# A change to a kernel

A Trainium2 kernel in raw Bass. Each change is traced through the code before it is run; then its result is given, and at the end why.

## The inputs

From the reference program:

~~~python
kernel_name = 'mk_sandwich_d1_jaxref_r8_1482c4'
_drawn_inputs = setup_inputs
def setup_inputs(seed: int=0):
    np.random.seed(seed)
    _w = jnp.asarray
    def _L0_attn_setup():
        import jax, jax.numpy as jnp
        import numpy as np
        B, N, E = (2, 256, 256)
        H, D = (16, 128)
        BASE = 10000.0
        def rope(t, offset=0):
            d = t.shape[-1]
            pos = jnp.arange(t.shape[1], dtype=jnp.float32) + offset
            inv = BASE ** (-jnp.arange(0, d, 2, dtype=jnp.float32) / d)
            ang = pos[:, None] * inv[None, :]
            cos = jnp.cos(ang)[None, :, None, :]
            sin = jnp.sin(ang)[None, :, None, :]
            t1, t2 = (t[..., :d // 2], t[..., d // 2:])
            return jnp.concatenate([t1 * cos - t2 * sin, t2 * cos + t1 * sin], axis=-1)
        key = jax.random.key(seed)
        ks = jax.random.split(key, 6)
        s = lambda k, shape, fan: jax.random.normal(k, shape, jnp.float32) / np.sqrt(fan)
        return {'x': jax.random.normal(ks[0], (B, N, E), jnp.float32), 'Wq': s(ks[1], (H * D, E), E), 'Wkv': s(ks[2], (2 * D, E), E), 'Wkvh': s(ks[3], (2 * H, E), E), 'Wg': s(ks[4], (2 * H, E), E), 'Wout': s(ks[5], (E, H * D), H * D)}
    _L0_attn_in = _L0_attn_setup()
    def _L0_ffn_setup():
        import jax, jax.numpy as jnp
        import numpy as np
        GROUP_SIZE = 64
        def ternary_quant(w_fp32, g=GROUP_SIZE):
            w = w_fp32.astype(jnp.bfloat16)
            w_g = w.reshape(-1, g)
            scale = jnp.clip(jnp.mean(jnp.abs(w_g), axis=-1, keepdims=True), 1e-08, None)
            q = jnp.clip(jnp.round(w_g / scale), -1, 1)
            w_hat = (q * scale).reshape(w.shape)
            return w + jax.lax.stop_gradient(w_hat - w)
        def rms_norm(x):
            eps = jnp.finfo(x.dtype).eps.astype(jnp.float32)
            xf = x.astype(jnp.float32)
            inv = jax.lax.rsqrt(jnp.mean(xf * xf, axis=-1, keepdims=True) + eps)
            return (xf * inv).astype(x.dtype)
        key = jax.random.key(seed)
        k1, k2, k3 = jax.random.split(key, 3)
        B, S, D = (2, 256, 256)
        H = 4 * D
        x = jax.random.normal(k1, (B, S, D), dtype=jnp.float32).astype(jnp.bfloat16)
        w_gate_up = jax.random.normal(k2, (2 * H, D), dtype=jnp.float32) * 0.02
        w_proj = jax.random.normal(k3, (D, H), dtype=jnp.float32) * 0.02
        return {'x': x, 'w_gate_up': w_gate_up, 'w_proj': w_proj}
    _L0_ffn_in = _L0_ffn_setup()
    _d = {'L0_attn_x': _L0_attn_in['x'], 'L0_attn_Wq': _L0_attn_in['Wq'], 'L0_attn_Wkv': _L0_attn_in['Wkv'], 'L0_attn_Wkvh': _L0_attn_in['Wkvh'], 'L0_attn_Wg': _L0_attn_in['Wg'], 'L0_attn_Wout': _L0_attn_in['Wout'], 'L0_ffn_w_gate_up': _L0_ffn_in['w_gate_up'], 'L0_ffn_w_proj': _L0_ffn_in['w_proj']}
    _x0 = _d['L0_attn_x']
    _d['L0_attn_x'] = jax.random.normal(jax.random.fold_in(jax.random.key(seed), 1), (16, 256, 256), dtype=_x0.dtype)
    del _x0
    return _d
def setup_inputs(seed=0):
    import zlib
    import numpy as np
    out = dict(_drawn_inputs(seed))
    spreads = {}
    factors = {}
    for name, (base, spread) in spreads.items():
        noise = np.random.default_rng([zlib.crc32(name.encode()), seed]).standard_normal(out[name].shape)
        drawn = base * np.exp(spread * noise) if base else spread * noise
        out[name] = jnp.asarray(drawn.astype(out[name].dtype))
    for name, factor in factors.items():
        out[name] = (out[name] * factor).astype(out[name].dtype)
    return out
~~~

## The kernel

This version passes the check below. Parts that the changes do not touch are left out, as marked.

~~~python
from contextlib import ExitStack
import numpy as np
import concourse.bass as bass
from concourse import mybir
F32 = mybir.dt.float32
F32R = mybir.dt.float32r
BF16 = mybir.dt.bfloat16
ACT = mybir.ActivationFunctionType
ALU = mybir.AluOpType
AX = mybir.AxisListType
P = 128
BATCH, N, E = 16, 256, 256
H, D = 16, 128
FF = 4 * E
GROUP = 64
# ... lines 16 to 21 left out
HP = 2
PAIRS = H // HP
STEPS = BATCH * PAIRS
FT = FF // P
MASKED = -1e30
ARENA = 15360
LAG = dict(project=0, cos=0, swap=0, key=0, rope=1, score=1, softmax=2, turn=3, value=4, out=5)
# ... lines 29 to 47 stand in the diff
ROWS_STEP = 1
KH_LEAD = 2
PLACE_DVE = {PAIRS - 6: 0, PAIRS - 4: 1, PAIRS - 2: 2, PAIRS: 3}
PLACE_POOL = {PAIRS: 4, PAIRS + 1: 5}
def sandwich_kernel(nc, x, wq, wkv, wkvh, wg, wout, wgu, wproj, rope, out):
    ctx = ExitStack()
    with ctx:
        def sb(name, shape, dt=F32):
            return ctx.enter_context(nc.sbuf_tensor(name, shape, dt))
        def sem(name):
            return ctx.enter_context(nc.semaphore(name))
        X = sb("X", [P, TILES, E])
        wq_hi = sb("wq_hi", [P, ET, H, D], F32R)
# ... lines 61 to 68 left out
        ident = sb("ident", [P, P])
        ident_bf = sb("ident_bf", [P, P], BF16)
        mask = sb("mask", [P, HP * P])
        ones = sb("ones", [P, 1])
# ... lines 73 to 89 left out
        def carve(*shape):
            n = int(np.prod(shape))
            a = arena[:, used[0]:used[0] + n]
            used[0] += n
            assert used[0] <= ARENA
            if len(shape) == 2:
                a = a.rearrange("p (a b) -> p a b", b=shape[1])
            return a
        rope_at = used[0]
        q_rot = [carve(HP, N) for _ in range(2)]
        q_cos = [carve(HP, N) for _ in range(2)]
        q_swap = [carve(HP, N) for _ in range(2)]
        kh_all = [carve(HP, N) for _ in range(4)]
        y_at = used[0]
        y_sb = carve(NT, E)
        y_norm = carve(NT, E)
        T_at = used[0]
        T = [carve(HP, 3 * P) for _ in range(2)]
        k_head = [carve(HP, N) for _ in range(2)]
        front_at_word = used[0]
        xn = carve(NT, E)
        k_cos, k_swap = carve(N), carve(N)
# ... lines 112 to 118 stand in the diff
        w_stage = carve(FF)
        w_words = [carve(FF // 2) for _ in range(4)]
        w_bf, w_signs, w_other, w_tern = (a.bitcast(BF16) for a in w_words)
        keys_at = used[0]
        keys = [carve(N) for _ in range(2)][::-1]
        carve(N)
        w_small = carve(64)
        small3 = carve(64)
        used[0] = y_at
        stage_kv = carve(2, E)
        stage_hg = carve(E)
# ... lines 130 to 141 left out
        w_sums = w_small[:, 0:16]
        w_half, w_scale, w_below = (w_small[:, i:i + 8].bitcast(BF16) for i in (16, 24, 32))
# ... lines 144 to 154 left out
        squares.append(carve(FT, N))
# ... lines 156 to 158 left out
        nmax = [small[:, 4 * i:4 * i + 4] for i in range(4)]
        rsum = [small[:, 16 + 4 * i:20 + 4 * i] for i in range(4)]
        rinv = [small[:, 96 + 8 * i:104 + 8 * i] for i in range(4)]
        ln1_stat = small[:, 48:60].rearrange("p (t a) -> p t a", a=6)
        ln1_agg = small[:, 60:64].rearrange("p (t a) -> p t a", a=2)
        ln1_rstd = small[:, 64:66]
        ln2_stat = small[:, 66:78].rearrange("p (t a) -> p t a", a=6)
        ln2_agg = small[:, 78:82].rearrange("p (t a) -> p t a", a=2)
        ln2_rstd = small[:, 82:84]
        gate_mark = small[:, 84:86]
        ln1_bias, ln2_bias = small[:, 86:88], small[:, 88:90]
        x2_stat = small3[:, 0:12].rearrange("p (t a) -> p t a", a=6)
        x2_agg = small3[:, 12:16].rearrange("p (t a) -> p t a", a=2)
        x2_rstd = small3[:, 16:18]
        z_stat = small3[:, 18:30].rearrange("p (t a) -> p t a", a=6)
# ... lines 174 to 178 left out
        minus_one = small3[:, 48:50]
        rows_dram = nc.dram_tensor("w_rows", [CHUNKS + 1, P, FF], F32, kind="Internal").ap()
        tern_dram = nc.dram_tensor("w_tern_t", [CHUNKS, P, FF // 2], F32, kind="Internal").ap()
        kh_dram = nc.dram_tensor("kh_rows", [BATCH, H, N], F32, kind="Internal").ap()
        psum = ctx.enter_context(nc.psum_tensor("psum", [P, 8, 512], F32))
        bank = [psum[:, i, :] for i in range(8)]
        Q_BANK, O_BANK, Y_BANK, F_BANK = bank[0], bank[5], bank[6], bank[7]
        S_BANK, PT_BANK = bank[1:3], bank[3:5]
        Z_BANK = [bank[4], bank[6]]
        heads = lambda ap, n: ap.rearrange("p (h n) -> p h n", n=n)
        consts = sem("consts")
        zeroed = sem("zeroed")
        tables_in = sem("tables_in")
        x_first, x_second, x_half, x_rest = (sem(f"x_{k}") for k in ("first", "second", "half", "rest"))
        w_in = {k: sem(f"w_in_{k}") for k in ("q0", "q1", "kv", "hg", "o")}
        w_turned, w_hi_done, w_lo_done = sem("w_turned"), sem("w_hi_done"), sem("w_lo_done")
        ln1_stats, ln1_aggr, ln1_eps, ln1_inv, ln1_biased, ln1_done = (
            sem(f"ln1_{k}") for k in ("stats", "aggr", "eps", "inv", "biased", "done"))
        xt_turned, xt_hi_done, xt_lo_done = sem("xt_turned"), sem("xt_hi_done"), sem("xt_lo_done")
        kg_ready, k_swapped, k_cos_done, k_sin_done, k_ready = (
            sem(k) for k in ("kg_ready", "k_swapped", "k_cos_done", "k_sin_done", "k_ready"))
        gate_exp, gate_one, decay_done, coef_done, kvw_done, cum_done = (
            sem(k) for k in ("gate_exp", "gate_one", "decay_done", "coef_done", "kvw_done", "cum_done"))
        v_ready, v_hi_done, v_lo_done, vh_turned, vh_copied = (
            sem(k) for k in ("v_ready", "v_hi_done", "v_lo_done", "vh_turned", "vh_copied"))
        kh_stored, kh_spread = sem("kh_stored"), sem("kh_spread")
        y_copied, ln2_stats, ln2_aggr, ln2_eps, ln2_inv, ln2_biased = (
            sem(k) for k in ("y_copied", "ln2_stats", "ln2_aggr", "ln2_eps", "ln2_inv", "ln2_biased"))
        ln2_done, x1_done = sem("ln2_done"), sem("x1_done")
        q_ready, q_swapped, q_cosined, q_sined, q_roped = (
            sem(k) for k in ("q_ready", "q_swapped", "q_cosined", "q_sined", "q_roped"))
        kh_in = [sem(f"kh_in{i}") for i in range(4)]
        k_scaled = sem("k_scaled")
        s_ready, s_max, p_exp, p_inv, p_ready = (
            sem(k) for k in ("s_ready", "s_max", "p_exp", "p_inv", "p_ready"))
        pt_ready, pt_hi_done, pt_lo_done, o_ready, o_hi_done, o_lo_done, y_added = (
            sem(k) for k in ("pt_ready", "pt_hi_done", "pt_lo_done", "o_ready", "o_hi_done", "o_lo_done", "y_added"))
        wt_rows, wt_in, wt_stored, wt_back = (sem(f"wt_{k}") for k in ("rows", "in", "stored", "back"))
        wt_cast, wt_summed, wt_scaled, wt_above, wt_compared, wt_decided, wt_signed, wt_changed, wt_done, wt_turned, wt_copied = (
            sem(f"wt_{k}") for k in ("cast", "summed", "scaled", "above", "compared", "decided", "signed", "changed", "done",
                                     "turned", "copied"))
        wgu_placed, wpr_placed = sem("wgu_placed"), sem("wpr_placed")
        x2_stats, x2_aggr, x2_eps, x2_neg, x2_inv, x2_biased, x2_norm, x2_turned, x2_hi_done, x2_lo_done = (
            sem(f"x2_{k}") for k in ("stats", "aggr", "eps", "neg", "inv", "biased", "norm", "turned", "hi_done",
                                     "lo_done"))
        gate_ready, up_ready, gate_silu, h_ready, h_squared, ht_hi_done, ht_lo_done = (
            sem(k) for k in ("gate_ready", "up_ready", "gate_silu", "h_ready", "h_squared", "ht_hi_done", "ht_lo_done"))
        h_added, h_summed, sum_ready, z_floored, z_ready = (
            sem(k) for k in ("h_added", "h_summed", "sum_ready", "z_floored", "z_ready"))
        z_stats, z_aggr, z_eps, z_neg, z_inv, z_biased, z_norm, res_done = (
            sem(k) for k in ("z_stats", "z_aggr", "z_eps", "z_neg", "z_inv", "z_biased", "z_norm", "res_done"))
        tile_done = sem("tile_done")
        stored = [sem(f"stored{i}") for i in range(2)]
# ... lines 232 to 240 left out
        def front_at(g0, s, stage):
            if g0 == 0 and FIRST.get(stage) == s:
                return PAIRS
            if g0 + 2 * PAIRS < STEPS and AHEAD.get(stage) == s:
                return g0 + 2 * PAIRS
            if 0 < g0 and g0 + PAIRS < STEPS and FRONT.get(stage) == s:
                return g0 + PAIRS
        def tail_at(g0, s, stage):
            if g0 == STEPS and TAIL_LAST[stage] == s:
                return g0 - PAIRS
            back = TAIL[stage] // PAIRS
            if TAIL[stage] % PAIRS == s and g0 >= (back + 1) * PAIRS and (g0 < STEPS or back):
                return g0 - (back + 1) * PAIRS
        def head_count(g, j):
            return g * HP + (j + 1)
        def chunk_at(g0, s, stage):
            at = g0 + s - PAIRS - WSTEP[stage]
            if at % ROUND == 0 and 0 <= at < CHUNKS * ROUND:
                return PAIRS + at
        def chunks_turned(c0):
            return min(CHUNKS, max(0, (c0 - PAIRS - ROUND) // ROUND))
        def chunks_done(c0, of=1):
            return (c0 + PAIRS) * of
# ... lines 264 to 317 left out
        def _(sp):
# ... lines 319 to 352 left out
            def batch(g0, par, steps):
                for s in range(steps):
# ... lines 355 to 374 left out
                    if c0 is not None:
                        rows = rows_flat[bass.ds(address(c0 * (P * FF // ROUND) + P * FF // 2), P * FF)]
# ... lines 377 to 379 left out
                    if c0 is not None:
                        rows = tern_flat[bass.ds(address(c0 * (P * FF // 2 // ROUND) - P * FF // 4), P * FF // 2)]
# ... lines 382 to 389 left out
            with sp.Fori(0, BATCH - 3, 2) as u:
                for i in range(2):
                    rows = out_rows[:, bass.ds(address((u + i) * NT), NT), :]
                    sp.wait_ge(res_done, u + i + 1)
                    sp.dma_start(rows, res[i]).then_inc(stored[i], 16)
# ... lines 395 to 402 left out
        def _(pool):
            nc.gpsimd.memset(minus_half[:, :], -0.5).then_inc(zeroed, 1)
            nc.gpsimd.memset(ident[:, :], 0.0).then_inc(zeroed, 1)
# ... lines 406 to 408 left out
            nc.gpsimd.memset(minus_one, -1.0).then_inc(zeroed, 1)
            pool.wait_ge(zeroed, 6)
            for m in (ident, ident_bf):
# ... lines 412 to 416 left out
            def invert_x(c0):
                pool.wait_ge(ln1_aggr, c0 + PAIRS)
                at_least(pool, ln1_done, c0)
                nc.gpsimd.tensor_tensor(ln1_rstd, ln1_agg[:, :, 1], eps[:, 0:1].to_broadcast([P, NT]), ALU.add)\
# ... lines 421 to 426 stand in the diff
            def key_rope(c0, par):
                pool.wait_ge(k_sin_done, c0 + PAIRS)
                pool.wait_ge(k_cos_done, c0 + PAIRS)
                at_least(pool, k_scaled, c0 - PAIRS)
                nc.gpsimd.tensor_tensor(keys[par], k_cos, k_swap, ALU.add).then_inc(k_ready, PAIRS)
            def invert_y(c0):
                pool.wait_ge(ln2_aggr, c0 + PAIRS)
                nc.gpsimd.tensor_tensor(ln2_rstd, ln2_agg[:, :, 1], eps[:, 0:1].to_broadcast([P, NT]), ALU.add)\
# ... lines 435 to 440 stand in the diff
                nc.gpsimd.tensor_tensor(xs, xs, y_norm, ALU.add).then_inc(x1_done, PAIRS)
            def queries_sin(g0, s):
                at = pair_at(g0, s, LAG["rope"])
                if at:
                    g, p, _ = at
                    swap, spread = q_swap[p % 2], sinq.unsqueeze(1).to_broadcast([P, HP, N])
                    pool.wait_ge(q_swapped, g + 1)
                    nc.gpsimd.tensor_tensor(swap, swap, spread, ALU.mult).then_inc(q_sined, 1)
            def queries_add(g0, s):
                at = pair_at(g0, s, LAG["rope"])
                if at:
# ... lines 452 to 455 left out
                    nc.gpsimd.tensor_tensor(q_rot[p % 2], q_cos[p % 2], q_swap[p % 2], ALU.add).then_inc(q_roped, 1)
            def scale_keys(g0, par, s):
                at = pair_at(g0, s, LAG["key"])
                if at:
# ... lines 460 to 464 left out
                    nc.gpsimd.tensor_tensor(k_head[p % 2], keys[par].unsqueeze(1).to_broadcast([P, HP, N]), kh_all[p % 4],
                                            ALU.mult).then_inc(k_scaled, 1)
            def normalise(g0, s):
                at = pair_at(g0, s, LAG["softmax"])
                if at:
                    g, p, _ = at
                    tb = T[p % 2].rearrange("p j (c m) -> p j c m", m=P)
# ... lines 472 to 477 stand in the diff
                nc.gpsimd.tensor_tensor(ht_lo[i][:, tiles, :], hid[i][:, tiles, :], ht_hi[i][:, tiles, :].bitcast(F32),
                                        ALU.subtract).then_inc(ht_lo_done, 1)
            def invert_x2(u):
                pool.wait_ge(x2_aggr, u * 2 * NT + 2 * NT)
                at_least(pool, x2_norm, u * NT)
                nc.gpsimd.tensor_tensor(x2_rstd, x2_agg[:, :, 1], eps[:, :].to_broadcast([P, NT]), ALU.add)\
                    .then_inc(x2_eps, 1)
                nc.gpsimd.tensor_tensor(x2_minus, x2_agg[:, :, 0], minus_one, ALU.mult).then_inc(x2_neg, 1)
# ... lines 486 to 489 left out
                nc.gpsimd.tensor_tensor(x2_bias, x2_minus, x2_rstd, ALU.mult).then_inc(x2_biased, 1)
            def invert_z(u, i):
# ... lines 492 to 494 left out
                nc.gpsimd.tensor_tensor(z_rstd, z_agg[:, :, 1], z_floor[i], ALU.add).then_inc(z_eps, 1)
                nc.gpsimd.tensor_tensor(z_minus, z_agg[:, :, 0], minus_one, ALU.mult).then_inc(z_neg, 1)
# ... lines 497 to 500 left out
                nc.gpsimd.tensor_tensor(z_bias, z_minus, z_rstd, ALU.mult).then_inc(z_biased, 1)
# ... lines 502 to 533 left out
            def batch(g0, par, steps):
                for s in range(steps):
# ... lines 536 to 540 left out
                    c0 = front_at(g0, s, "invert")
                    if c0 is not None:
                        invert_x(c0)
                    c0 = tail_at(g0, s, "invert")
                    if c0 is not None:
                        invert_y(c0)
                    c0 = front_at(g0, s, "key_sin")
                    if c0 is not None:
                        key_sin(c0)
                    c0 = front_at(g0, s, "key_rope")
                    if c0 is not None:
                        key_rope(c0, 1 - par)
# ... lines 553 to 558 stand in the diff
            pool.wait_ge(tables_in, 16)
            key_sin(0)
            key_rope(0, 0)
# ... lines 562 to 566 left out
        def _(pe):
            def three_passes(o, pairs_hi_lo, start=True, stop=True, skip=False):
                passes = [ab for ah, al, bh, bl in pairs_hi_lo for ab in ((ah, bh), (ah, bl), (al, bh))]
                for i, (a, b) in enumerate(passes):
                    last = nc.tensor.matmul(o, a, b, start=start and i == 0, stop=stop and i == len(passes) - 1,
                                            skip_group_check=skip)
                return last
            def turn_weight(i):
# ... lines 575 to 593 left out
                for o, i_ in blocks:
                    n = i_.shape[0]
                    last = nc.tensor.transpose(o, i_, ident[0:n, 0:n])
                last.then_inc(w_turned, 1)
            def turn_x(c0, par):
                pe.wait_ge(ln1_done, c0 + PAIRS)
                at_least(pe, vh_copied, c0)
                if chunks_turned(c0):
                    pe.wait_ge(wt_copied, ROUND + ROUND * chunks_turned(c0))
                for k in range(ET):
                    for t in range(NT):
                        last = nc.tensor.transpose(F_BANK[:, k * N + t * P:k * N + (t + 1) * P],
                                                   xn[:, t, k * P:(k + 1) * P], ident[:, :])
                last.then_inc(xt_turned, PAIRS)
            def project_keys(c0, par):
                pe.wait_ge(xt_lo_done, c0 + PAIRS)
                xs = [(xt_hi[par][:, k, :], xt_lo[par][:, k, :]) for k in range(ET)]
                three_passes(F_BANK[:, 0:N], [(wkv_hi[:, k, 0:D], wkv_lo[:, k, 0:D], *xs[k]) for k in range(ET)])
# ... lines 612 to 618 stand in the diff
                         wkv_hi[:, k, D:2 * D], wkv_lo[:, k, D:2 * D]) for k in range(ET)])
                last.then_inc(v_ready, PAIRS)
            def turn_vh(c0, par):
# ... lines 622 to 629 stand in the diff
                for j in range(HP):
                    last = nc.tensor.matmul(S_BANK[0][:, j * N:(j + 1) * N], ident[0:2 * H, j:j + 1].to_broadcast([2 * H, P]),
                                            kv_cum[0][0:2 * H, :], start=True, stop=True, skip_group_check=True)
                last.then_inc(kh_spread, 1)
            def project(g0, par, s):
                at = pair_at(g0, s, LAG["project"])
                if at:
# ... lines 637 to 642 left out
                    for j in range(HP):
                        h = p * HP + j
                        last = three_passes(Q_BANK[:, j * N:(j + 1) * N],
                                            [(wq_hi[:, k, h, :], wq_lo[:, k, h, :], xt_hi[par][:, k, :],
                                              xt_lo[par][:, k, :]) for k in range(ET)])
                    last.then_inc(q_ready, 1)
# ... lines 649 to 664 left out
            def turn(g0, par, s):
# ... lines 666 to 678 left out
            def value(g0, par, s):
                at = pair_at(g0, s, LAG["value"])
                if at:
                    g, p, back = at
                    vh, vl, ph, pl = vals_hi[par ^ back], vals_lo[par ^ back], pt_hi[p % 2], pt_lo[p % 2]
# ... lines 684 to 693 left out
            def project_out(g0, par, s):
                at = pair_at(g0, s, LAG["out"])
                if at:
# ... lines 697 to 702 left out
                    for j in range(HP):
                        h = p * HP + j
                        for t in range(NT):
                            ts = slice(t * P, (t + 1) * P)
                            last = three_passes(Y_BANK[:, t * E:(t + 1) * E],
# ... lines 708 to 711 left out
            def weights_turn(g0, s):
                c0 = chunk_at(g0, s, "turn")
                if c0 is not None:
# ... lines 715 to 717 left out
                    for a in range(FF // P):
                        last = nc.tensor.transpose(b[:, a * P:(a + 1) * P], w_tern[:, a * P:(a + 1) * P], ident_bf[:, :])
                    last.then_inc(wt_turned, ROUND)
            def up(u, i, c):
# ... lines 722 to 727 left out
                for half, gone in enumerate((gate_silu, h_ready)):
                    at_least(pe, gone, u * (FT // FC) + (c - 1))
                    for j in range(FC):
                        col = half * FF + (c * FC + j) * P
                        parts = [(k, part[i]) for k in range(ET) for part in (x2_hi, x2_lo)]
                        for n, (k, part) in enumerate(parts):
                            last = nc.tensor.matmul(bank[c % 2 * 2 + half][:, j * N:(j + 1) * N], wgu_t[:, k, col:col + P],
# ... lines 735 to 737 left out
            def sum_tiles(u, i, tiles):
                at_least(pe, z_floored, u)
                for t in range(NT):
                    for f in tiles:
                        last = nc.tensor.matmul(O_BANK[:, t:t + 1], squares[i][:, f, t * P:(t + 1) * P], ones[:, :],
                                                start=t == 0 and f == 0, stop=f == tiles[-1], skip_group_check=True)
                last.then_inc(sum_ready, 1)
            def down(u, i):
                for c in range(FT // FC):
# ... lines 747 to 755 left out
                    for t in range(NT):
                        parts = [(f, part[i]) for f in range(c * FC, (c + 1) * FC) for part in (ht_hi, ht_lo)]
                        for n, (f, part) in enumerate(parts):
                            last = nc.tensor.matmul(Z_BANK[i][:, t * E:(t + 1) * E], part[:, f, t * P:(t + 1) * P],
# ... lines 760 to 762 left out
            def step(u0, s):
# ... lines 764 to 780 left out
                if at:
# ... lines 782 to 784 left out
                    for k in range(ET):
                        for t in range(NT):
                            last = nc.tensor.transpose(F_BANK[:, k * N + t * P:k * N + (t + 1) * P],
                                                       x2n[i][:, t, k * P:(k + 1) * P], ident[:, :])
                    last.then_inc(x2_turned, 1)
# ... lines 790 to 792 left out
            def batch(g0, par, steps):
                for s in range(steps):
                    turn(g0, par, s)
                    value(g0, par, s)
                    c0 = front_at(g0, s, "vh")
                    if c0 is not None:
                        turn_vh(c0, 1 - par)
                    project(g0, par, s)
# ... lines 801 to 806 stand in the diff
                    weights_turn(g0, s)
                    for i in later_turns(g0, s):
# ... lines 809 to 811 left out
                    c0 = front_at(g0, s, "turn")
                    if c0 is not None:
                        turn_x(c0, 1 - par)
                    c0 = front_at(g0, s, "values")
# ... lines 816 to 831 left out
        def _(act):
# ... lines 833 to 837 left out
            def norm_x(c0, tiles):
# ... lines 839 to 841 left out
                for t in tiles:
                    nc.scalar.activation(xn[:, t, :], xs[:, t, :], ACT.Identity, bias=ln1_bias[:, t:t + 1],
                                         scale=ln1_rstd[:, t:t + 1]).then_inc(ln1_done, PAIRS // NT)
            def norm_y(c0, tiles):
                act.wait_ge(ln2_biased, c0 + PAIRS)
                act.wait_ge(x1_done, c0 + PAIRS)
                for t in tiles:
                    nc.scalar.activation(y_norm[:, t, :], y_sb[:, t, :], ACT.Identity, bias=ln2_bias[:, t:t + 1],
                                         scale=ln2_rstd[:, t:t + 1]).then_inc(ln2_done, PAIRS // NT)
# ... lines 851 to 860 left out
            def gates(c0):
# ... lines 862 to 868 left out
            def values_hi(c0, par):
# ... lines 870 to 887 left out
            def exponent(g0, s):
                at = pair_at(g0, s, LAG["softmax"])
                if at:
# ... lines 891 to 893 left out
                    for j in range(HP):
                        act.wait_ge(s_max, head_count(g, j))
                        nc.scalar.activation(tb[:, j, 0:2 * P], tb[:, j, 0:2 * P], ACT.Exp, scale=-1.0,
                                             bias=nmax[p % 4][:, 2 * j:2 * j + 1], accum_out=rsum[p % 4][:, 2 * j:2 * j + 1])
# ... lines 898 to 1042 left out
        def _(dve):
            nc.vector.memset(whg_hi[:, :, 4 * H:P].bitcast(F32), 0.0).then_inc(ln2_done, PAIRS)
            nc.vector.memset(whg_lo[:, :, 4 * H:P].bitcast(F32), 0.0).then_inc(x1_done, PAIRS)
            nc.vector.memset(ones[:, :], 1.0).then_inc(wt_copied, ROUND)
# ... lines 1047 to 1060 left out
                    nc.vector.bn_stats(ln1_stat[:, t, :], xs[:, t, :]).then_inc(ln1_stats, PAIRS // NT)
            def gather_x(c0):
# ... lines 1063 to 1072 stand in the diff
                                        xt_hi[par][:, :, :].rearrange("p k n -> p (k n)").bitcast(F32), ALU.subtract)\
                    .then_inc(xt_lo_done, PAIRS)
            rows = slice(0, 2 * H)
            def keys_cos(c0):
# ... lines 1077 to 1079 left out
                nc.vector.tensor_tensor(k_cos, F_BANK[:, 0:N], cosk, ALU.mult).then_inc(k_cos_done, PAIRS)
            def gates_one(c0):
                dve.wait_ge(gate_exp, c0 + PAIRS)
                nc.vector.tensor_scalar(gate_e[rows, :], gate_e[rows, :], 1.0, None, ALU.add).then_inc(gate_one, PAIRS)
            def decays(c0, half):
                dve.wait_ge(gate_one, c0 + PAIRS)
                if half == 0:
                    nc.vector.memset(decay[rows, 0:1], 1.0).then_inc(decay_done, PAIRS // 2)
                first, last = half * P + 1, (half + 1) * P + (half == 0)
                nc.vector.reciprocal(decay[rows, first:last], gate_e[rows, first - 1:last - 1])\
                    .then_inc(decay_done, PAIRS // 4)
            def coefs(c0):
                dve.wait_ge(decay_done, c0 + PAIRS)
                nc.vector.tensor_tensor_scan(coef[rows, :], decay[rows, :], ones[rows, :].to_broadcast([2 * H, N]), 1.0,
                                             ALU.mult, ALU.mult)\
# ... lines 1095 to 1107 stand in the diff
                nc.vector.tensor_tensor(vals_lo[par][:, :, :].rearrange("p t d -> p (t d)"), F_BANK[:, 0:N],
                                        vals_hi[par][:, :, :].rearrange("p t d -> p (t d)").bitcast(F32), ALU.subtract)\
                    .then_inc(v_lo_done, PAIRS)
            def copy_vh(c0, par):
                dve.wait_ge(vh_turned, c0 + PAIRS)
                at_least(dve, pt_hi_done, (c0 - PAIRS) * HP)
                nc.vector.tensor_copy(vh_col[par][:, :, :].rearrange("p t h -> p (t h)"), F_BANK[:, 0:NT * 2 * H])\
                    .then_inc(vh_copied, PAIRS)
            def stats_y(c0):
                dve.wait_ge(y_copied, c0 + PAIRS)
                for t in range(NT):
                    nc.vector.bn_stats(ln2_stat[:, t, :], y_sb[:, t, :]).then_inc(ln2_stats, PAIRS // NT)
            def gather_y(c0):
# ... lines 1121 to 1130 stand in the diff
                    g, p, _ = at
                    dve.wait_ge(q_ready, g + 1)
                    at_least(dve, q_roped, g - 1)
                    nc.vector.tensor_tensor(q_cos[p % 2], heads(Q_BANK, N), cosq.unsqueeze(1).to_broadcast([P, HP, N]),
                                            ALU.mult).then_inc(q_cosined, 1)
# ... lines 1136 to 1156 left out
            def split_pt(g0, par, s, j):
                at = pair_at(g0, s, LAG["turn"])
                if at:
                    g, p, back = at
                    vh, h, b = vh_col[par ^ back], H + p * HP + j, PT_BANK[j]
                    dve.wait_ge(pt_hi_done, head_count(g, j))
                    at_least(dve, o_ready, g - 1)
                    for t, (o, i) in enumerate(((slice(j * N, (j + 1) * N), slice(0, N)),
                                                (slice(HP * N + j * P, HP * N + (j + 1) * P), slice(N, N + P)))):
                        last = nc.vector.scalar_tensor_tensor(pt_lo[p % 2][:, o], b[:, i], vh[:, t, h:h + 1],
                                                              pt_hi[p % 2][:, o].bitcast(F32), ALU.mult, ALU.subtract)
                    last.then_inc(pt_lo_done, 1)
# ... lines 1169 to 1176 left out
            def weights_sum(g0, s):
                c0 = chunk_at(g0, s, "sum")
                if c0 is not None:
# ... lines 1180 to 1194 stand in the diff
                c0 = chunk_at(g0, s, "above")
                if c0 is not None:
                    dve.wait_ge(wt_scaled, chunks_done(c0, 3))
                    nc.vector.tensor_tensor(heads(w_signs, GROUP), heads(w_bf, GROUP), spread_groups(w_half), ALU.is_gt)\
                        .then_inc(wt_above, ROUND)
            def weights_below(g0, s):
                c0 = chunk_at(g0, s, "below")
                if c0 is not None:
                    dve.wait_ge(wt_stored, chunks_done(c0))
                    nc.vector.tensor_tensor(heads(w_other, GROUP), heads(w_bf, GROUP), spread_groups(w_below), ALU.is_lt)\
                        .then_inc(wt_compared, ROUND)
            def weights_decide(g0, s):
                c0 = chunk_at(g0, s, "decide")
                if c0 is not None:
                    dve.wait_ge(wt_above, chunks_done(c0))
                    dve.wait_ge(wt_compared, chunks_done(c0))
                    nc.vector.tensor_tensor(w_signs, w_signs, w_other, ALU.subtract).then_inc(wt_decided, ROUND)
            def weights_sign(g0, s):
                c0 = chunk_at(g0, s, "sign")
                if c0 is not None:
                    dve.wait_ge(wt_decided, chunks_done(c0))
                    nc.vector.tensor_tensor(heads(w_signs, GROUP), heads(w_signs, GROUP), spread_groups(w_scale), ALU.mult)\
                        .then_inc(wt_signed, ROUND)
            def weights_change(g0, s):
                c0 = chunk_at(g0, s, "change")
                if c0 is not None:
                    dve.wait_ge(wt_signed, chunks_done(c0))
# ... lines 1222 to 1317 left out
            def batch(g0, par, steps):
                if isinstance(g0, int) and g0 == 0:
                    dve.wait_ge(x_second, 16)
                for s in range(steps):
# ... lines 1322 to 1325 left out
                    c0 = front_at(g0, s, "split_lo")
                    if c0 is not None:
                        split_x(c0, 1 - par)
                    c0 = front_at(g0, s, "key_cos")
                    if c0 is not None:
                        keys_cos(c0)
                    for half, stage in enumerate(("decay_a", "decay_b")):
                        c0 = front_at(g0, s, stage)
                        if c0 is not None:
                            decays(c0, half)
# ... lines 1336 to 1344 stand in the diff
                        gather_y(c0)
                    invert_sums(g0, s)
# ... lines 1347 to 1358 stand in the diff
                    for t, stage in enumerate(("stats_a", "stats_b")):
                        c0 = front_at(g0, s, stage)
                        if c0 is not None:
                            stats_x(c0, (t,))
                            if t == NT - 1:
                                gather_x(c0)
# ... lines 1365 to 1377 stand in the diff
                    split_o(g0, s)
                    if not is_first(g0, s):
                        queries_cos(g0, s)
                    for j in range(HP):
                        split_pt(g0, par, s, j)
                    for j in range(HP):
# ... lines 1384 to 1389 stand in the diff
                        values_lo(0, 0)
                    place_up(g0, s)
                    early_unit_step(g0, s, step)
# ... lines 1393 to 1399 stand in the diff
            for i in range(2, LATER):
                weight_lo(i)
            dve.wait_ge(tables_in, 16)
            gates_one(0)
# ... lines 1404 to 1409 left out
            sum_kv(0, 0)
# ... lines 1411 to 1431 left out
~~~

## The check

Each version is built for the chip and then run in the instruction-level simulator with its race detector on. The run must end, and the outputs must be finite and agree with the reference within bounds. A version can fail by a data race, a semaphore race, a deadlock, NaN or inf, wrong values, a read of memory that it has not written, or a refusal by the build. The simulator fills memory that was never written with NaN and refuses most reads of bytes that still belong to an earlier tile.

## Change 1, to the kernel above

~~~diff
--- before.py
+++ after.py
@@ -29,19 +29,19 @@
 DRAIN = LAG["out"] + 3
 VH_STEP = 1
 FRONT = dict(turn=0, split=0, split_lo=1, keys=1, gates=2, gates_one=2, key_swap=2, key_cos=3, key_sin=3, key_rope=4,
-             decay_a=3, decay_b=4, coef=5, weigh=5, sum=6, store=6, values=5, values_hi=6, values_lo=6, vh=7)
-AHEAD = dict(stats_a=3, stats_b=4, invert=5, bias=6, norm_a=6, norm_b=7)
-FIRST = dict(stats_a=0, stats_b=0, invert=0, bias=1, norm_a=1, norm_b=1, turn=2, split=2, split_lo=3, keys=3, gates=4,
-             gates_one=4, key_swap=4, key_cos=5, key_sin=5, key_rope=6, decay_a=5, decay_b=5, coef=5, weigh=5, sum_late=5,
-             store=6, values=5, values_hi=6, values_lo=6, vh=7)
-TAIL = dict(copy=5, stats=7, invert=7, bias=8, norm_a=11, norm_b=12, add=14)
-TAIL_LAST = dict(copy=5, stats=6, invert=6, bias=7, norm_a=7, norm_b=7, add=7)
+             decay_a=3, decay_b=4, coef=5, weigh=5, sum=5, store=6, values=5, values_hi=6, values_lo=6, vh=7)
+AHEAD = dict(stats_a=3, stats_b=4, invert=5, norm_a=6, norm_b=7)
+FIRST = dict(stats_a=0, stats_b=0, invert=0, norm_a=1, norm_b=1, turn=2, split=2, split_lo=3, keys=3, gates=4,
+             gates_one=4, key_swap=4, key_cos=5, key_sin=5, key_rope=6, decay_a=5, decay_b=6, coef=6, weigh=6, sum=6,
+             store=6, values=6, values_hi=7, values_lo=7, vh_late=7)
+TAIL = dict(copy=5, stats=7, invert=7, norm_a=11, norm_b=12, add=14)
+TAIL_LAST = dict(copy=5, stats=6, invert=6, norm_a=7, norm_b=7, add=7)
 FLAG = dict(stats=0, norm=1, turn=1, up=2, sum=3, down=3, z=3, out=4)
 FDRAIN = FLAG["out"]
 FLEAD = 8
 FSTART = PAIRS + 1
 FC = 2
-WSTEP = dict(cast=1, sum=2, scale=3, above=8, below=10, decide=15, sign=16, change=16, finish=17, turn=23, copy=23,
+WSTEP = dict(cast=1, sum=2, scale=2, above=8, below=10, decide=15, sign=16, change=17, finish=17, turn=23, copy=23,
              store_chunk=23, next_load=13)
 CHUNKS = 6
 ROUND = 2 * PAIRS
@@ -112,7 +112,7 @@
         gate_e = carve(N)
         decay = carve(N)
         coef = carve(N)
-        kvw = carve(N)
+        carve(N)
         kv_cum = [carve(N) for _ in range(2)]
         small = carve(128)
         w_stage_at = used[0]
@@ -421,6 +421,9 @@
                     .then_inc(ln1_eps, PAIRS)
                 pool.wait_ge(ln1_eps, c0 + PAIRS)
                 nc.gpsimd.tensor_tensor(ln1_rstd, ln1_rstd, minus_half[:, 0:NT], ALU.pow).then_inc(ln1_inv, PAIRS)
+                pool.wait_ge(ln1_inv, c0 + PAIRS)
+                nc.gpsimd.scalar_tensor_tensor(ln1_bias, ln1_agg[:, :, 0], -1.0, ln1_rstd, ALU.mult, ALU.mult)\
+                    .then_inc(ln1_biased, PAIRS)
             def key_sin(c0):
                 pool.wait_ge(k_swapped, c0 + PAIRS)
                 nc.gpsimd.tensor_tensor(k_swap, k_swap, sink, ALU.mult).then_inc(k_sin_done, PAIRS)
@@ -435,6 +438,9 @@
                     .then_inc(ln2_eps, PAIRS)
                 pool.wait_ge(ln2_eps, c0 + PAIRS)
                 nc.gpsimd.tensor_tensor(ln2_rstd, ln2_rstd, minus_half[:, 0:NT], ALU.pow).then_inc(ln2_inv, PAIRS)
+                pool.wait_ge(ln2_inv, c0 + PAIRS)
+                nc.gpsimd.scalar_tensor_tensor(ln2_bias, ln2_agg[:, :, 0], -1.0, ln2_rstd, ALU.mult, ALU.mult)\
+                    .then_inc(ln2_biased, PAIRS)
             def residual(c0):
                 pool.wait_ge(ln2_done, c0 + 2 * PAIRS)
                 xs = x_tiles(c0)
@@ -472,6 +478,15 @@
                     r = rinv[p % 4].rearrange("p (j c) -> p j c", j=HP)[:, :, 0:3]
                     pool.wait_ge(p_inv, g + 1)
                     nc.gpsimd.tensor_tensor(tb, tb, r.unsqueeze(3).to_broadcast([P, HP, 3, P]), ALU.mult).then_inc(p_ready, 1)
+            def weights_scale(g0, s):
+                c0 = chunk_at(g0, s, "scale")
+                if c0 is not None:
+                    pool.wait_ge(wt_summed, chunks_done(c0))
+                    nc.gpsimd.tensor_scalar(w_scale, w_sums, 1.0 / GROUP, 1e-8, ALU.mult, ALU.max).then_inc(wt_scaled, ROUND)
+                    nc.gpsimd.tensor_scalar(w_half, w_sums, 0.5 / GROUP, 0.5e-8, ALU.mult, ALU.max)\
+                        .then_inc(wt_scaled, ROUND)
+                    nc.gpsimd.tensor_scalar(w_below, w_sums, -0.5 / GROUP, -0.5e-8, ALU.mult, ALU.min)\
+                        .then_inc(wt_scaled, ROUND)
             def split_hidden(u, i, c):
                 tiles = slice(c * FC, (c + 1) * FC)
                 pool.wait_ge(ht_hi_done, u * (FT // FC) + (c + 1))
@@ -553,6 +568,7 @@
                     c0 = tail_at(g0, s, "add")
                     if c0 is not None:
                         residual(c0)
+                    weights_scale(g0, s)
                     place_down(g0, s)
                     early_unit_step(g0, s, step)
             invert_x(0)
@@ -612,7 +628,7 @@
                 three_passes(F_BANK[:, N:2 * N], [(whg_hi[:, k, :], whg_lo[:, k, :], *xs[k]) for k in range(ET)])\
                     .then_inc(kg_ready, PAIRS)
             def project_values(c0, par):
-                pe.wait_ge(kvw_done, c0 + PAIRS)
+                pe.wait_ge(cum_done, c0 + PAIRS)
                 for t in range(NT):
                     last = three_passes(F_BANK[:, t * D:(t + 1) * D], [
                         (xt_hi[par][:, k, t * P:(t + 1) * P], xt_lo[par][:, k, t * P:(t + 1) * P],
@@ -622,8 +638,8 @@
                 pe.wait_ge(cum_done, c0 + PAIRS)
                 pe.wait_ge(v_lo_done, c0 + PAIRS)
                 for t in range(NT):
-                    last = nc.tensor.matmul(F_BANK[:, t * 2 * H:(t + 1) * 2 * H], kv_cum[par][0:2 * H, t * P:(t + 1) * P],
-                                            ident[0:2 * H, 0:2 * H], start=True, stop=True)
+                    last = nc.tensor.transpose(F_BANK[:, t * 2 * H:(t + 1) * 2 * H], kv_cum[par][0:2 * H, t * P:(t + 1) * P],
+                                               ident[0:2 * H, 0:2 * H])
                 last.then_inc(vh_turned, PAIRS)
             def spread_first():
                 pe.wait_ge(cum_done, PAIRS)
@@ -801,6 +817,9 @@
                     score(g0, par, s)
                     if is_first(g0, s - VH_STEP):
                         turn_vh(0, 0)
+                    c0 = front_at(g0, s, "vh_late")
+                    if c0 is not None:
+                        turn_vh(c0, 1 - par)
                     c0 = front_at(g0, s, "keys")
                     if c0 is not None:
                         project_keys(c0, 1 - par)
@@ -1063,10 +1082,6 @@
                 dve.wait_ge(ln1_stats, c0 + PAIRS)
                 for t in range(NT):
                     nc.vector.bn_aggr(ln1_agg[:, t, :], ln1_stat[:, t, :]).then_inc(ln1_aggr, PAIRS // NT)
-            def bias_x(c0):
-                dve.wait_ge(ln1_inv, c0 + PAIRS)
-                nc.vector.scalar_tensor_tensor(ln1_bias, ln1_agg[:, :, 0], -1.0, ln1_rstd, ALU.mult, ALU.mult)\
-                    .then_inc(ln1_biased, PAIRS)
             def split_x(c0, par):
                 dve.wait_ge(xt_hi_done, c0 + PAIRS)
                 nc.vector.tensor_tensor(xt_lo[par][:, :, :].rearrange("p k n -> p (k n)"), F_BANK,
@@ -1095,13 +1110,13 @@
                     .then_inc(coef_done, PAIRS)
             def weigh_kv(c0):
                 dve.wait_ge(coef_done, c0 + PAIRS)
-                nc.vector.tensor_tensor(kvw[rows, :], F_BANK[rows, N:2 * N], coef[rows, :], ALU.mult)\
+                nc.vector.tensor_tensor(F_BANK[rows, N:2 * N], F_BANK[rows, N:2 * N], coef[rows, :], ALU.mult)\
                     .then_inc(kvw_done, PAIRS)
             def sum_kv(c0, par):
                 dve.wait_ge(kvw_done, c0 + PAIRS)
                 at_least(dve, kh_stored, c0 * (16 // PAIRS) - 16)
-                nc.vector.tensor_tensor_scan(kv_cum[par][rows, :], ones[rows, :].to_broadcast([2 * H, N]), kvw[rows, :], 0.0,
-                                             ALU.mult, ALU.add)\
+                nc.vector.tensor_tensor_scan(kv_cum[par][rows, :], ones[rows, :].to_broadcast([2 * H, N]), F_BANK[rows, N:2 * N],
+                                             0.0, ALU.mult, ALU.add)\
                     .then_inc(cum_done, PAIRS)
             def values_lo(c0, par):
                 dve.wait_ge(v_hi_done, c0 + PAIRS)
@@ -1121,10 +1136,6 @@
                 dve.wait_ge(ln2_stats, c0 + PAIRS)
                 for t in range(NT):
                     nc.vector.bn_aggr(ln2_agg[:, t, :], ln2_stat[:, t, :]).then_inc(ln2_aggr, PAIRS // NT)
-            def bias_y(c0):
-                dve.wait_ge(ln2_inv, c0 + PAIRS)
-                nc.vector.scalar_tensor_tensor(ln2_bias, ln2_agg[:, :, 0], -1.0, ln2_rstd, ALU.mult, ALU.mult)\
-                    .then_inc(ln2_biased, PAIRS)
             def queries_cos(g0, s):
                 at = pair_at(g0, s, LAG["cos"])
                 if at:
@@ -1180,15 +1191,6 @@
                     dve.wait_ge(wt_cast, chunks_done(c0))
                     nc.vector.tensor_reduce(w_sums, heads(w_bf, GROUP), AX.X, ALU.add, apply_absolute_value=True)\
                         .then_inc(wt_summed, ROUND)
-            def weights_scale(g0, s):
-                c0 = chunk_at(g0, s, "scale")
-                if c0 is not None:
-                    dve.wait_ge(wt_summed, chunks_done(c0))
-                    nc.vector.tensor_scalar(w_scale, w_sums, 1.0 / GROUP, 1e-8, ALU.mult, ALU.max).then_inc(wt_scaled, ROUND)
-                    nc.vector.tensor_scalar(w_half, w_sums, 0.5 / GROUP, 0.5e-8, ALU.mult, ALU.max)\
-                        .then_inc(wt_scaled, ROUND)
-                    nc.vector.tensor_scalar(w_below, w_sums, -0.5 / GROUP, -0.5e-8, ALU.mult, ALU.min)\
-                        .then_inc(wt_scaled, ROUND)
             def spread_groups(a):
                 return a.unsqueeze(2).to_broadcast([P, FF // GROUP, GROUP])
             def weights_above(g0, s):
@@ -1336,9 +1338,6 @@
                     c0 = front_at(g0, s, "coef")
                     if c0 is not None:
                         coefs(c0)
-                    c0 = front_at(g0, s, "sum")
-                    if c0 is not None:
-                        sum_kv(c0, 1 - par)
                     c0 = tail_at(g0, s, "stats")
                     if c0 is not None:
                         stats_y(c0)
@@ -1347,12 +1346,6 @@
                     c0 = front_at(g0, s, "vh")
                     if c0 is not None:
                         copy_vh(c0, 1 - par)
-                    c0 = front_at(g0, s, "bias")
-                    if c0 is not None:
-                        bias_x(c0)
-                    c0 = tail_at(g0, s, "bias")
-                    if c0 is not None:
-                        bias_y(c0)
                     c0 = front_at(g0, s, "gates_one")
                     if c0 is not None:
                         gates_one(c0)
@@ -1365,13 +1358,12 @@
                     c0 = front_at(g0, s, "weigh")
                     if c0 is not None:
                         weigh_kv(c0)
-                    c0 = front_at(g0, s, "sum_late")
+                    c0 = front_at(g0, s, "sum")
                     if c0 is not None:
                         sum_kv(c0, 1 - par)
                     c0 = front_at(g0, s, "values_lo")
                     if c0 is not None:
                         values_lo(c0, 1 - par)
-                    weights_scale(g0, s)
                     weights_decide(g0, s)
                     weights_change(g0, s)
                     weights_finish(g0, s)
@@ -1384,6 +1376,9 @@
                         maxima(g0, s, j)
                     if is_first(g0, s - VH_STEP):
                         copy_vh(0, 0)
+                    c0 = front_at(g0, s, "vh_late")
+                    if c0 is not None:
+                        copy_vh(c0, 1 - par)
                     for i in later_turns(g0, s):
                         weight_lo(i)
                     if is_first(g0, s):
@@ -1393,7 +1388,6 @@
             dve.wait_ge(x_first, 16)
             stats_x(0, range(NT))
             gather_x(0)
-            bias_x(0)
             weight_lo(0)
             weight_lo(1)
             split_x(0, 0)
~~~

### Trace

1. Hunks in order.
 - Schedule: `FRONT` sum goes 6→5. `bias` leaves `AHEAD`, `FIRST`, `TAIL` and `TAIL_LAST`. In `FIRST`, decay_b, coef, weigh, sum and values become 6, values_hi and values_lo 7, and vh becomes `vh_late=7`. `WSTEP` scale goes 3→2, change 16→17.
 - Arena: `kvw` becomes an unnamed `carve(N)`.
 - Pool: `invert_x` and `invert_y` gain a wait and a `scalar_tensor_tensor` writing `ln1_bias`/`ln2_bias`. Pool also gains `weights_scale`, called at the end of each step.
 - PE: `project_values` waits `cum_done`; `turn_vh` uses `transpose`; `vh_late` follows `score`.
 - DVE: `bias_x`, `bias_y` and `weights_scale` go. `weigh_kv` writes `F_BANK[rows, N:2*N]` in place and `sum_kv` scans it. One sum call remains, and `copy_vh` gains a late call.

2. Space and names. The anonymous `carve(N)` advances `used[0]` by the same 256 words, so later arena addresses stay. The printed readers of `kvw` were `weigh_kv` and `sum_kv`, both rewritten. Any use in a left-out line cannot be judged.

3. In-place weighting. Does any operand break a PSUM rule? `weigh_kv` has one PSUM input, `F_BANK[rows, N:2*N]`, one SBUF input, `coef`, and an fp32 PSUM output. The scan has `ones` in SBUF and one PSUM input. The Trainium skill's PSUM page allows VectorE one tensor input from PSUM and 4-byte writes, so both forms stand. `F_BANK` is 512 fp32, and columns 256:512 are half of one bank. The scan follows `dve.wait_ge(kvw_done, c0 + PAIRS)`, so the DVE read-after-write has its semaphore.

4. Can PE overwrite those words too early? `project_values` targets `t * D:(t + 1) * D`, hence columns 0:256 for t=0,1, and waits `cum_done`, raised by the scan itself. The changed wait keeps PE out of the bank while DVE scans. Its starting matmul clears status bits only, and nothing accumulates on the kvw columns. The gate read is ordered by gate_exp, gate_one, decay, coef, then weigh; `decays` supplies 4+2 in half 0 and 2 in half 1, making the 8 required. ACT's `key_swap` read touches the same bank, whatever its columns, but its lines are left out.

5. First batch, g0=0, c0=8. At DVE step 5, decay_a runs. At step 6 the code order is decay_b, coef, weigh, sum, with `cum_done` reaching 16. PE reaches `values` at step 6 and needs 8+8=16. At step 7 ACT makes values_hi, DVE values_lo, and PE's late `turn_vh` follows `score`. DVE runs `values_lo`, then `maxima`, then `copy_vh`. `maxima` needs `score`, which precedes the late turn on PE; `values_lo` needs PE step 6. No cycle appears. At g0=8, `turn_x(16)` uses `at_least(pe, vh_copied, c0)`, that is 16, supplied by copies for c0=0 and c0=8.

6. Middle batch, g0=16, c0=24, `FRONT`: coef, weigh and sum all run at DVE step 5 in that order, and `values` on PE at step 5 waits 32. `vh=7` stays, and `vh_late` is in no table but `FIRST`, so it is not issued twice. `store=6` comes after sum 5; in the first batch both are step 6, the pairing `FRONT` had. The last front has g0+8<128, so g0=112 and c0=120 use the same numbers. `kv_cum` reuse stays guarded by `kh_stored` and by DVE's earlier wait on `vh_turned`.

7. The transpose takes `kv_cum` [32,128] and a 32×32 identity to [128,32] fp32, twice, filling 64 columns. Input and output are fp32; the skill's PSUM page says transposes write the input dtype. Nothing accumulates there.

8. LayerNorm bias on Pool. `pool.wait_ge(ln1_inv, c0 + PAIRS)` orders `ln1_rstd`. Does a later `gather_x` overwrite `ln1_agg` while Pool still reads it? DVE no longer performs that read itself. The chain is `ln1_biased`, ACT norm, `ln1_done`, PE `turn_x`, split hi, and DVE `split_x` waiting `xt_hi_done`. At g0=0, `split_lo=3` is ahead of the AHEAD `gather_x` at step 4; in steady batches split is step 1. The ACT wait on `ln1_biased` sits in left-out lines. Writing `ln1_bias` again is held by `at_least(pool, ln1_done, c0)`.

9. The same for `ln2_agg`. `norm_y` prints `act.wait_ge(ln2_biased, c0 + PAIRS)`. Norms for the older batch run at tail 11 and 12, steps 3 and 4; ACT's next y copy is step 5, and `stats_y` waits `y_copied`. So the old Pool read ends before the new `gather_y`. At the last tail, invert is step 6 and norms 7. At startup `invert_x(0)` makes the bias, replacing `bias_x(0)`.

10. `weights_scale` on Pool. Chunk 0 has c0=8: `wt_summed` must be 16, and three increments of 16 give 48, matching `chunks_done(c0, 3)`. DVE sums at WSTEP 2, and Pool's call ends the same step, so it merely waits. May it overwrite `w_scale` while DVE signs the previous chunk? Sign is 16, `weights_change` at 17 waits `wt_signed`, and the next sum is 18, followed by Pool's wait. `w_half` and `w_below` are covered by `weights_decide` at 15, which waits `wt_above` and `wt_compared`. The next write of `w_sums` is behind `weights_above`, which waited all three scale results. Change at 17 still precedes finish in DVE's order; the guard of the next cast against `w_bf` is left out.

11. Pool operand legality. `ln1_bias`, `ln1_agg`, `ln1_rstd` and the weight statistics are all SBUF, so the PSUM prohibition is not met. Yet printed Pool arithmetic was all `tensor_tensor`: `x2_minus` is made by multiplying by `minus_one`, and `minus_half` feeds `pow`. That pattern raises the question whether Pool accepts `scalar_tensor_tensor` with an immediate. The Trainium skill does not say, and the left-out Pool lines show no such use. This remains open, with refusal by the build the form it would take.

12. Weighing. The buffers moved across engines keep an ordering chain, counts agree, and the in-place PSUM access is legal. The riskiest new access is the scan over `F_BANK` columns 256:512 against PE's values; `pe.wait_ge(cum_done, c0 + PAIRS)` closes it. The main doubt is the builder's view of the Pool immediate operations, which no printed line decides. A pass is expected, with a substantial chance of refusal.

Verdict before the run: it passes the check (chance of passing: 58 in 100).

### Result

The version was refused by the build.

~~~text
ValueError: I-460: Engine Pool is invalid for TensorScalarPtr instruction. Must be DVE. A scalar_tensor_tensor runs only on the Vector engine (DVE), and the compiler refuses the program. Use nc.vector.scalar_tensor_tensor
  line 1424, in kernel: sandwich_kernel(nc, *args, out)
  line 402, in sandwich_kernel: @block.gpsimd
  line 574, in _: invert_x(0)
  line 425, in invert_x: nc.gpsimd.scalar_tensor_tensor(ln1_bias, ln1_agg[:, :, 0], -1.0, ln1_rstd, ALU.mult, ALU.mult)\
~~~

## Trying a fix

Step 11 found it: line 425 in `invert_x`, reached from `invert_x(0)` at line 574, is the Pool `scalar_tensor_tensor` refused as I-460. `invert_y` repeats it. Both need Pool `tensor_tensor` products, the negation through `minus_one`, ordered by halves of the eps count.

~~~diff
--- before.py
+++ after.py
@@ -419,9 +419,10 @@
                 at_least(pool, ln1_done, c0)
                 nc.gpsimd.tensor_tensor(ln1_rstd, ln1_agg[:, :, 1], eps[:, 0:1].to_broadcast([P, NT]), ALU.add)\
-                    .then_inc(ln1_eps, PAIRS)
+                    .then_inc(ln1_eps, PAIRS // 2)
+                nc.gpsimd.tensor_tensor(ln1_bias, ln1_agg[:, :, 0], minus_one, ALU.mult).then_inc(ln1_eps, PAIRS // 2)
                 pool.wait_ge(ln1_eps, c0 + PAIRS)
                 nc.gpsimd.tensor_tensor(ln1_rstd, ln1_rstd, minus_half[:, 0:NT], ALU.pow).then_inc(ln1_inv, PAIRS)
                 pool.wait_ge(ln1_inv, c0 + PAIRS)
-                nc.gpsimd.scalar_tensor_tensor(ln1_bias, ln1_agg[:, :, 0], -1.0, ln1_rstd, ALU.mult, ALU.mult)\
+                nc.gpsimd.tensor_tensor(ln1_bias, ln1_bias, ln1_rstd, ALU.mult)\
                     .then_inc(ln1_biased, PAIRS)
             def key_sin(c0):
@@ -436,9 +437,10 @@
                 pool.wait_ge(ln2_aggr, c0 + PAIRS)
                 nc.gpsimd.tensor_tensor(ln2_rstd, ln2_agg[:, :, 1], eps[:, 0:1].to_broadcast([P, NT]), ALU.add)\
-                    .then_inc(ln2_eps, PAIRS)
+                    .then_inc(ln2_eps, PAIRS // 2)
+                nc.gpsimd.tensor_tensor(ln2_bias, ln2_agg[:, :, 0], minus_one, ALU.mult).then_inc(ln2_eps, PAIRS // 2)
                 pool.wait_ge(ln2_eps, c0 + PAIRS)
                 nc.gpsimd.tensor_tensor(ln2_rstd, ln2_rstd, minus_half[:, 0:NT], ALU.pow).then_inc(ln2_inv, PAIRS)
                 pool.wait_ge(ln2_inv, c0 + PAIRS)
-                nc.gpsimd.scalar_tensor_tensor(ln2_bias, ln2_agg[:, :, 0], -1.0, ln2_rstd, ALU.mult, ALU.mult)\
+                nc.gpsimd.tensor_tensor(ln2_bias, ln2_bias, ln2_rstd, ALU.mult)\
                     .then_inc(ln2_biased, PAIRS)
             def residual(c0):
~~~

Both refused forms become the kind of Pool instruction that `x2_minus` and `x2_bias` already use. Each eps count still gains 4 + 4 = 8, so its wait covers the negation before the in-place product. The earlier bias writes stay behind the guards of `ln1_rstd` and `ln2_rstd`. The refusal may have hidden another: `tensor_scalar` on Pool in `weights_scale`. The moved first-batch stages also remain untested against left-out uses of `F_BANK`. Chance of passing: 66 in 100.

The patched version passed the check.

The run confirms that the two `scalar_tensor_tensor` calls were the only refused instructions: `weights_scale`, whose `tensor_scalar` calls stayed on Pool, was built, and the moved first-batch stages passed with it, though no run tested them alone and the patched version was not run on a chip. Only `invert_x` prints a direct guard, `at_least(pool, ln1_done, c0)`; in `invert_y` the earlier writes are held through `ln2_aggr`, a chain that runs back over left-out ACT lines. The patch cures the fault and keeps the bias work on Pool, at the price of one more Pool instruction in each of `invert_x` and `invert_y`.

## Why change 1 failed

The rule comes from the build's message: a `scalar_tensor_tensor` runs only on the Vector engine. It concerns the instruction itself, so no count, operand or ordering could have made it legal on Pool. Before the change the same expressions stood as `nc.vector.scalar_tensor_tensor` in `bias_x` and `bias_y`, and the engine prefix protected them.

On a chip. The build refuses this version, so no program exists and nothing reaches a chip.

The trace in hindsight. Step 11 reached the right place and asked whether Pool accepts `scalar_tensor_tensor`, then left it open; step 12 forecast a pass over it. Step 11 tied the doubt to "an immediate", and step 12 widened it to "the Pool immediate operations". What mattered was the instruction: the `tensor_scalar` calls of `weights_scale` carry immediates on Pool and stand in the patched version.

The printed code gave a strong hint. `invert_x2` on Pool forms the same bias from `x2_agg`, `minus_one` and `x2_rstd` with two `tensor_tensor` calls, with `x2_neg` raised by the first, and `invert_z` does likewise, while DVE spelled it as one `scalar_tensor_tensor`. A buffer of minus ones and an additional semaphore make sense if the fused form is unavailable on Pool.

Step 8 traced the ordering of this operation before its legality was settled, so its conclusion concerned a program that could not be built. Step 11's remark that the left-out Pool lines show no such use had no support, since those lines are not printed. Step 2 counts `weigh_kv` among the readers of `kvw`, but it was the writer and `sum_kv` the reader. Steps 1 and 10 put Pool's `weights_scale` at the end of the step, but `place_down` and `early_unit_step` follow it. Neither slip bears on the refusal. The counts recomputed in steps 4 and 10 (8 increments from `decays`, 48 for `wt_scaled`) hold.

To carry over. When a change moves an instruction from `nc.vector` to `nc.gpsimd`, check that the operation itself is allowed on Pool before tracing its ordering; `scalar_tensor_tensor` is DVE only. A Pool block that already spells the same formula as two `tensor_tensor` calls is a sign of that limit.
